# A change to a kernel

A Trainium2 kernel in Tile for eight cores. Each change is traced through the code before it is run; then its result is given, and at the end why.

## The inputs

The reference program's inputs, by name, type and shape, before any split over the cores:

~~~text
x: bfloat16 [32, 128, 64, 64]
L0_conv_kernels: bfloat16 [4, 128, 128, 3, 3]
L0_conv_fc_w: bfloat16 [4, 128]
L0_conv_fc_b: bfloat16 [4]
L1_attn_w_down: bfloat16 [16, 128]
L1_attn_b_down: bfloat16 [16]
L1_attn_in_proj_w: bfloat16 [48, 16]
L1_attn_in_proj_b: bfloat16 [48]
L1_attn_out_proj_w: bfloat16 [16, 16]
L1_attn_out_proj_b: bfloat16 [16]
L1_attn_w_up: bfloat16 [128, 16]
L1_attn_b_up: bfloat16 [128]
L1_attn_gate: bfloat16 [1]
L1_attn_ln_gamma: bfloat16 [128]
L1_attn_ln_beta: bfloat16 [128]
L1_ffn_W: bfloat16 [128, 128]
L1_ffn_V: bfloat16 [128, 128]
L1_ffn_gamma: bfloat16 [128]
L1_ffn_beta: bfloat16 [128]
~~~

## The kernel

This version passes the check below. Parts that the changes do not touch are left out, as marked.

~~~python
import numpy as np
import ml_dtypes
from concourse import mybir, bass
from concourse.libnrt import (
    PhysicalAddress,
    get_dma_mask_from_physical,
    logical_to_physical_core_id,
)
F32 = mybir.dt.float32
BF = mybir.dt.bfloat16
ACTF = mybir.ActivationFunctionType
ALU = mybir.AluOpType
NB, T = 4, 4096
WARM = 6
L = 8
HC = T // L // 2
def input_shard_spec():
    return {"x": (("core_a", "core_b", "hbm"), None, None, None)}
def _consts():
    p = np.arange(128)
    ident = np.eye(128)
    cen = np.eye(128) - 1.0 / 128
# ... lines 23 to 53 left out
    pm = ((p[:, None] // 16) % 2 == np.arange(2)[None, :]).astype(np.float64)
# ... lines 55 to 58 left out
def kernel(tc, ins, outs):
    nc = tc.nc
    out = outs[0]
    V, S, G, PE = nc.vector, nc.scalar, nc.gpsimd, nc.tensor
# ... lines 63 to 65 left out
    xbd = [nc.dram_tensor(f"xbd{b}", [4160, 16], BF) for b in range(NB)]
    sgd = [nc.dram_tensor(f"sgd{b}", [1, 4608], BF) for b in range(NB)]
    mnd = [nc.dram_tensor(f"mnd{b}", [1, 4608], BF) for b in range(NB)]
    r2d = [nc.dram_tensor(f"r2d{b}", [4, 17, 72], BF) for b in range(NB)]
    r3d = [nc.dram_tensor(f"r3d{b}", [4, 17, 72], BF) for b in range(NB)]
    def mm(o, l, r, start=True, stop=True, **kw):
        return PE.matmul(o, lhsT=l, rhs=r, start=start, stop=stop, **kw)
    with tc.sbuf_pool(name="cst", bufs=1) as cp, tc.sbuf_pool(name="big", bufs=1) as bp:
        xt = [bp.tile([128, T + 8], BF, name=f"xt{b}") for b in range(NB)]
        Z = bp.tile([128, NB * (32 + T) + 8], BF, name="Z")
# ... lines 76 to 80 left out
        cb = cp.tile([128, cbn.shape[1]], BF, name="cb")
        cf = cp.tile([128, cfn.shape[1]], F32, name="cf")
        nc.sync.dma_start(out=cb[:], in_=cbd[:, :])
        nc.sync.dma_start(out=cf[:], in_=cfd[:, :])
        ident, cen, bdm = cb[:, 0:128], cb[:, 128:256], cb[:, 256:384]
# ... lines 86 to 88 left out
        ga, rm, pm = cf[:, 0:128], cf[:, 128:132], cf[:, 132:134]
        def load(name, shape, src, q=None):
            t = cp.tile(shape, BF, name=name)
            (q or nc.sync).dma_start(out=t[:], in_=src)
            return t
        kern = cp.tile([128, 4, 1152], BF, name="kern")
        with nc.allow_non_contiguous_dma(reason="tiny weights"):
# ... lines 96 to 101 left out
            qk4 = cp.tile([4, 2, 4, 16], BF, name="qk4")
# ... lines 103 to 124 left out
        WA = cp.tile([128, 17], BF, name="WA")
        WUPr = cp.tile([128, 4, 128], BF, name="WUPr")
        WTL = cp.tile([128, 128], BF, name="WTL")
        MBD = cp.tile([128, 4, 128], BF, name="MBD")
        WV = cp.tile([128, 8, 22], BF, name="WV")
        wtT = cp.tile([128, 128], BF, name="wtT")
        wt = cp.tile([128, 128], F32, name="wt")
        vT = cp.tile([128, 128], BF, name="vT")
        sg = cp.tile([128, 1], F32, name="sg")
        shalf = cp.tile([128, 1], F32, name="shalf")
        epsc = cp.tile([128, 1], F32, name="epsc")
        V.memset(epsc[:], 1e-5)
        zrow = cp.tile([64, 16], BF, name="zrow")
# ... lines 138 to 140 left out
        zs = cp.tile([1, 512], BF, name="zs")
# ... lines 142 to 146 left out
        bnst = cp.tile([128, NB, 14, 6], F32, name="bnst")
        mbs = cp.tile([128, NB, 2], F32, name="mbs")
# ... lines 149 to 151 left out
        with ExitStack() as st:
# ... lines 153 to 160 left out
            NV = 3
            gps = [wk1.tile([128, 66 * 66 + 4], BF, name=f"gp{i}") for i in range(2)]
            SBS = [wk1.tile([128, 2, 1008], BF, name=f"SB{i}") for i in range(2)]
            VTs = [wk1.tile([128, 8, 144], BF, name=f"VT{i}") for i in range(NV)]
            VRs = [wk1.tile([128, 8, 32], BF, name=f"VR{i}") for i in range(NV)]
# ... lines 166 to 171 left out
            GRs = [wk1.tile([128, 192], BF, name=f"GR{i}") for i in range(NV)]
            R2s = [wk1.tile([72, 128], BF, name=f"R2{i}") for i in range(4)]
            for t_ in VTs + VRs + GRs + R2s:
                G.memset(t_[:], 0.0)
            def weights_a():
                wdT = wk1.tile([128, 16], BF, name="wdT")
                p = psM.tile([128, 512], F32, name="pm")
                mm(p[:, 0:16], wdn[:], ident[0:16, 0:16])
                V.tensor_copy(wdT[:], p[:, 0:16])
                p = psM.tile([128, 512], F32, name="pm")
# ... lines 182 to 184 left out
                qkR = wk1.tile([4, 2, 4, 8, 16], BF, name="qkR")
# ... lines 186 to 188 left out
                for h in range(4):
                    p = psM.tile([128, 512], F32, name="pm")
# ... lines 191 to 196 left out
                ipR = wk1.tile([16, 2, 8, 16], BF, name="ipR")
                for s_ in range(2):
                    V.tensor_copy(ipR[:, s_], ip16[:, 1 + s_].unsqueeze(1).to_broadcast([16, 8, 16]))
                bq = wk1.tile([16, 6], BF, name="bq")
                V.tensor_scalar(bq[:], hm[0:16, :], ipb[:, 0:1], None, ALU.mult)
                p = psM.tile([128, 512], F32, name="pm")
# ... lines 203 to 208 left out
            def weights_b():
# ... lines 210 to 213 left out
                wupTP = wk1.tile([16, 128], BF, name="wupTP")
                p = psM.tile([128, 512], F32, name="pm")
                mm(p[0:16, 0:128], wupn[:], cen)
                V.tensor_copy(wupTP[:], p[0:16, 0:128])
                opx = wk1.tile([16, 4, 32], BF, name="opx")
                V.memset(opx[:], 0.0)
                V.tensor_copy(opx[:, :, 0:16], opw[:].unsqueeze(1).to_broadcast([16, 4, 16]))
                p = psM.tile([128, 512], F32, name="pm")
                mm(p[0:16, 0:1], opwT[:], ip16b(wk1, V, ipb))
                ovec = wk1.tile([16, 1], BF, name="ovec")
                V.tensor_tensor(ovec[:], p[0:16, 0:1], opb[:], ALU.add)
                V.tensor_copy(opx[:, :, 16:17], ovec[:].unsqueeze(1).to_broadcast([16, 4, 1]))
                bupx = wk1.tile([128, 4, 32], BF, name="bupx")
                V.memset(bupx[:], 0.0)
                V.tensor_copy(bupx[:, :, 16:17], bup[:].unsqueeze(1).to_broadcast([128, 4, 1]))
                p = psM.tile([128, 512], F32, name="pm")
# ... lines 230 to 234 left out
                p = psM.tile([128, 512], F32, name="pm")
# ... lines 236 to 239 left out
                wT = wk1.tile([128, 128], BF, name="wT")
                p = psM.tile([128, 512], F32, name="pm")
                mm(p[:, 0:128], ffw[:], ident)
                V.tensor_copy(wT[:], p[:, 0:128])
                p = psM.tile([128, 512], F32, name="pm")
                mm(p[:, 0:128], cen, wT[:])
                V.tensor_copy(wtT[:], p[:, 0:128])
                p = psM.tile([128, 512], F32, name="pm")
                mm(p[:, 0:128], wT[:], cen)
                V.tensor_copy(wt[:], p[:, 0:128])
                p = psM.tile([128, 512], F32, name="pm")
                mm(p[:, 0:128], ffv[:], ident)
                V.tensor_copy(vT[:], p[:, 0:128])
            CV = {}
            def conv_stats(b, i):
                if i == 0:
                    CV[b] = wk.tile([128, 8, 6], F32, name="gst")
                V.bn_stats(CV[b][:, i, :], xt[b][:, 512 * i : 512 * i + 512])
            def prep_1(b):
                stt = CV[b]
                mv = wk3.tile([128, 2], F32, name="mv")
                V.bn_aggr(mv[:], stt[:])
                mq = wk.tile([128, 2], F32, name="mq")
                V.tensor_copy(mq[:, 0:1], mv[:, 0:1])
                V.scalar_tensor_tensor(mq[:, 1:2], mv[:, 0:1], mv[:, 0:1], mv[:, 1:2], ALU.mult, ALU.add)
                CV[b] = (mv, mq)
            def prep_2(b):
                mv, mq = CV[b]
                p = psM.tile([128, 512], F32, name="pm")
                mm(p[:, 0:2], ga, mq[:])
                gs = wk3.tile([128, 2], F32, name="gs")
                V.tensor_copy(gs[:], p[:, 0:2])
                sm = wk3.tile([128, 8], F32, name="sm")
                V.tensor_scalar(sm[:, 0:1], gs[:, 0:1], gs[:, 0:1], -1.0, ALU.mult, ALU.mult)
                V.tensor_tensor(sm[:, 0:1], sm[:, 0:1], gs[:, 1:2], ALU.add)
                CV[b] = (mv, gs, sm)
            def prep_3(b):
# ... lines 277 to 281 left out
                pb = wk.tile([128, 128], BF, name="pb")
# ... lines 283 to 293 left out
            def prep_4(b):
                g_, sm, pb = CV[b]
                p = psM.tile([128, 512], F32, name="pm")
                mm(p[:, 4:8], pb[:], fcw[:])
                cz = wk.tile([128, 12], F32, name="cz")
                V.tensor_tensor(cz[:, 0:4], p[:, 4:8], fcb[:], ALU.add)
                CV[b] = (g_, sm, cz)
            def prep_5(b):
                g_, sm, cz = CV[b]
                S.activation(cz[:, 4:8], cz[:, 0:4], ACTF.Exp, scale=-1.0)
                V.tensor_scalar(cz[:, 4:8], cz[:, 4:8], 1.0, None, ALU.add)
                V.reciprocal(cz[:, 4:8], cz[:, 4:8])
                V.tensor_reduce(sm[:, 4:5], cz[:, 4:8], mybir.AxisListType.X, ALU.max)
                V.tensor_scalar(cz[:, 4:8], cz[:, 4:8], sm[:, 4:5], None, ALU.subtract)
            def prep_6(b):
                g_, sm, cz = CV[b]
                S.activation(cz[:, 8:12], cz[:, 4:8], ACTF.Exp)
                V.tensor_reduce(sm[:, 5:6], cz[:, 8:12], mybir.AxisListType.X, ALU.add)
                V.reciprocal(sm[:, 5:6], sm[:, 5:6])
                V.tensor_scalar(cz[:, 8:12], cz[:, 8:12], sm[:, 5:6], None, ALU.mult)
                ck = wk1.tile([128, 4, 128], BF, name="ck")
                for k in range(4):
                    V.tensor_scalar(ck[:, k, :], ident, cz[:, 8 + k : 9 + k], None, ALU.mult)
                CV[b] = (g_, ck)
            def conv_wd(b, u):
                if u == 0:
                    CV[b] = (*CV[b], wk.tile([128, 9, 128], BF, name="wd"))
                g_, ck, wd = CV[b]
                kv = kern[:].rearrange("p k (i t) -> p k i t", t=9)
                t0, t1 = ((0, 4), (4, 8), (8, 9))[u]
                p = psM.tile([128, 512], F32, name="pm")
                for ti, tap in enumerate(range(t0, t1)):
                    for k in range(4):
                        mm(p[:, 128 * ti : 128 * ti + 128], kv[:, k, :, tap], ck[:, k, :], k == 0, k == 3)
                V.tensor_copy(wd[:, t0:t1, :].rearrange("p a b -> p (a b)"), p[:, 0 : 128 * (t1 - t0)])
            def conv_half(b, u):
                blk, hf = u // 2, u % 2
                x_ = xt[b]
                g_, ck, wd = CV[b]
                if hf == 0:
                    alt = b == 1 and blk < 4 and blk % 2 == 1
                    CV[b, "p"] = psM.tile([128, 512], F32, name="pm") if alt else pc.tile([128, 512], F32, name="pconv")
                p = CV[b, "p"]
# ... lines 337 to 345 left out
                if hf == 1:
                    V.tensor_tensor(x_[:, 512 * blk : 512 * blk + 512], p[:], x_[:, 512 * blk : 512 * blk + 512], ALU.add)
            def conv_first(k):
                g_, ck, wd = CV[0]
                p = psM.tile([128, 512], F32, name="pm") if k % 2 else pc.tile([128, 512], F32, name="pconv")
                for tap in range(9):
# ... lines 352 to 357 left out
                    )
                cs = slice(512 * k, 512 * k + 512)
                V.tensor_tensor(xt[0][:, cs], p[:], xt[0][:, cs], ALU.add)
            def batch_tiles(b, o):
                o.A = wk1.tile([128, 32, 18], F32, name="A")
                o.sb = SBS[b % 2]
                o.ot, o.kv, o.es, o.vs, o.ln, o.sq, o.po, o.us = {}, {}, {}, {}, {}, {}, {}, {}
            def ln1_sq(b, o, k0, k1):
                x_ = xt[b]
                n = k1 - k0
                sq = wk.tile([128, 1280], BF, name="sq")
                for i in range(0, n, 5):
                    m = min(5, n - i)
                    xs = x_[:, 128 * (k0 + i) : 128 * (k0 + i + m)]
                    G.tensor_tensor(sq[:, 128 * i : 128 * (i + m)], xs, xs, ALU.mult)
                o.sq[k0] = sq
            def ln1_mm(b, o, k0, k1):
                x_ = xt[b]
                n = k1 - k0
                sq = o.sq[k0]
                p = psM.tile([128, 512], F32, name="pm")
                for i in range(n):
                    tk = 128 * (k0 + i)
                    mm(p[:, 18 * i : 18 * i + 17], x_[:, tk : tk + 128], WA[:])
                    mm(p[:, 18 * i + 17 : 18 * i + 18], sq[:, 128 * i : 128 * i + 128], onec)
                V.tensor_copy(o.A[:, k0:k1].rearrange("p i c -> p (i c)"), p[:, 0 : 18 * n])
            def fin_1(b, o):
                A = o.A
                vr = wk.tile([128, 32], F32, name="vr")
                V.tensor_tensor(vr[:], A[:, :, 16], A[:, :, 16], ALU.mult)
                V.tensor_tensor(vr[:], A[:, :, 17], vr[:], ALU.subtract)
                o.vr = vr
            def fin_2(b, o):
                A, vr = o.A, o.vr
                lv = wk.tile([128, 32], F32, name="lv")
                S.activation(lv[:], vr[:], ACTF.Ln, bias=epsc[:, 0:1])
                rho = wk.tile([128, 32], F32, name="rho")
                S.activation(rho[:], lv[:], ACTF.Exp, scale=-0.5)
                sig = wk.tile([128, 64], BF, name="sig")
                S.activation(sig[:, 0:32], lv[:], ACTF.Exp, scale=0.5)
                XB = wk1.tile([128, 32, 16], BF, name="XB")
                V.tensor_tensor(A[:, :, 0:16], A[:, :, 0:16], rho[:].unsqueeze(2).to_broadcast([128, 32, 16]), ALU.mult)
                V.tensor_tensor(XB[:], A[:, :, 0:16], bdn[:].unsqueeze(1).to_broadcast([128, 32, 16]), ALU.add)
                nc.sync.dma_start(out=xbd[b][0:4096, :].rearrange("(k p) d -> p k d", p=128), in_=XB[:])
                V.tensor_copy(sig[:, 32:64], A[:, :, 16])
                o.sig = sig
            def fin_3(b, o):
                sig = o.sig
                o.fp = wk.tile([128, 1008], BF, name="fp")
                o.fe = wk.tile([128, 1008], BF, name="fe")
                o.fo = wk.tile([128, 1008], BF, name="fo")
                o.fpr = wk.tile([128, 7, 8, 16], BF, name="fpr")
                p = psM.tile([128, 512], F32, name="pm")
                mm(p[0:64, 0:128], sig[:], ident)
                sgt = wk.tile([64, 128], BF, name="sgt")
                V.tensor_copy(sgt[:], p[0:64, 0:128])
                nc.sync.dma_start(out=sgd[b][0, 0:4096].rearrange("(k p) -> k p", p=128), in_=sgt[0:32])
                nc.sync.dma_start(out=mnd[b][0, 0:4096].rearrange("(k p) -> k p", p=128), in_=sgt[32:64])
                for r in range(4):
                    for par in range(2):
                        t0 = 1008 * r + 72 * par
                        nc.sync.dma_start(
                            out=o.fp[32 * r + 16 * par : 32 * r + 16 * par + 16, :].rearrange("p (m d) -> p m d", d=16),
                            in_=xbd[b][t0 : t0 + 1008, :].rearrange("(m j) d -> j m d", j=16),
                        )
                for r in range(4):
                    for par in range(2):
                        t0 = 1008 * r + 72 * par
                        nc.sync.dma_start(
                            out=o.sb[32 * r : 32 * r + 17, par, :], in_=sgd[b][:, t0 : t0 + 1008].to_broadcast([17, 1008])
                        )
                for par in range(2):
                    nc.sync.dma_start(
                        out=o.sb[21:128:32, par, :],
                        in_=mnd[b][0, 72 * par : 72 * par + 4032].rearrange("(r c) -> r c", c=1008),
                    )
                for h in range(2):
                    cs = slice(0, 576) if h == 0 else slice(576, 1008)
                    w0, nw = (0, 4) if h == 0 else (4, 3)
                    V.tensor_scalar(o.fe[:, cs], o.fp[:, cs], pm[:, 0:1], None, ALU.mult)
                    V.tensor_scalar(o.fo[:, cs], o.fp[:, cs], pm[:, 1:2], None, ALU.mult)
                    G.tensor_copy(
                        o.fpr[:, w0 : w0 + nw],
                        o.fp[:, cs].rearrange("p (w c) -> p w c", c=144)[:, :, 128:144].unsqueeze(2).to_broadcast([128, nw, 8, 16]),
                    )
            ROUNDS = [[(0, 0), (0, 1), (1, 0)], [(1, 1), (2, 0), (2, 1)], [(3, 0), (3, 1), None]]
            cnt = [0]
            def kv_step(b, o, w):
                c0 = 144 * w
                vi = cnt[0] % NV
                cnt[0] += 1
                VT, VR = VTs[vi], VRs[vi]
                fp = o.fp
                pg = psM.tile([128, 512], F32, name="pm")
                for h in range(3):
                    mm(pg[:, 144 * h : 144 * h + 144], MBD[:, h, :], fp[:, c0 : c0 + 144])
                Gs = wk3.tile([128, 4, 144], BF, name="Gs")
                if cnt[0] % 2:
                    V.tensor_copy(Gs[:, 0:3].rearrange("p a b -> p (a b)"), pg[:, 0:432])
                else:
                    S.copy(Gs[:, 0:3].rearrange("p a b -> p (a b)"), pg[:, 0:432])
                pv = psM.tile([128, 512], F32, name="pm")
                wvf = WV[:].rearrange("p a b -> p (a b)")
                mm(pv[:, 352:496], MBD[:, 3, :], fp[:, c0 : c0 + 144])
                mm(pv[:, 0:176], fp[:, c0 : c0 + 128], wvf)
                mm(pv[:, 176:352], o.fpr[:, w].rearrange("p a b -> p (a b)"), wvf)
                V.tensor_copy(Gs[:, 3], pv[:, 352:496])
                GsR = GRs[vi]
                G.tensor_copy(GsR[:, 64:128].rearrange("p (h c) -> p h c", c=16), Gs[:, :, 128:144])
                pvv = pv[:, 0:352].rearrange("p (m s c) -> p m s c", m=2, c=22)
                ee = wk3.tile([128, 2, 8, 6], BF, name="ee")
                S.activation(ee[:].rearrange("p m s c -> p (m s) c"), pv[:, 0:352].rearrange("p (a c) -> p a c", c=22)[:, :, 16:22], ACTF.Exp)
                V.tensor_tensor(VR[:, :, 16:22], ee[:, 1], remm.rearrange("p (s c) -> p s c", c=6), ALU.mult)
                V.tensor_tensor(
                    VT[:].rearrange("p s (h c) -> p s h c", c=36)[:, :, :, 0:4],
                    pvv[:, 0, :, 0:16].rearrange("p s (h c) -> p s h c", c=4),
                    ee[:, 0, :, 1:5].unsqueeze(3).to_broadcast([128, 8, 4, 4]), ALU.mult,
                )
                V.tensor_tensor(
                    VR[:, :, 0:16].rearrange("p s (h c) -> p s h c", c=4),
                    pvv[:, 1, :, 0:16].rearrange("p s (h c) -> p s h c", c=4),
                    VR[:, :, 17:21].unsqueeze(3).to_broadcast([128, 8, 4, 4]), ALU.mult,
                )
                V.tensor_copy(VT[:, :, 17:117:33], ee[:, 0, :, 1:5])
                V.tensor_copy(VT[:, :, 16:22:5], ee[:, 0, :, 0:6:5])
                o.kv[w] = (Gs, GsR, VT, VR)
            def s_round(b, o, w, rd):
                c0 = 144 * w
                Gs, GsR, VT, VR = o.kv[w]
                fe, fo = o.fe, o.fo
                ps = psS.tile([128, 4, 512], F32, name="ps")
                for k, it in enumerate(ROUNDS[rd]):
                    if it is not None:
                        h, par = it
                        f = fo if par else fe
                        for r in range(4):
                            rs = slice(32 * r, 32 * r + 32)
                            mv_ = f[rs, c0 : c0 + 144].rearrange("p (t d) -> p d t", d=16)
                            mm(ps[:, r, 144 * k : 144 * k + 144], Gs[rs, h, 0:128], mv_)
                    else:
                        for par in range(2):
                            f = fo if par else fe
                            for r in range(4):
                                rs = slice(32 * r, 32 * r + 32)
                                mv_ = f[rs, c0 : c0 + 144].rearrange("p (t d) -> p d t", d=16)
                                mm(ps[:, r, 144 * k : 144 * k + 144], GsR[rs, 64 - 64 * par : 192 - 64 * par], mv_, par == 0, par == 1)
                e = ep.tile([128, 4, 432], BF, name="e")
                S.activation(e[:], ps[:, :, 0:432], ACTF.Exp)
                o.es[w, rd] = e
            def av_part(b, o, w, rds):
                Gs, GsR, VT, VR = o.kv[w]
                if 0 in rds:
                    o.po[w] = psM.tile([128, 512], F32, name="pm")
                po = o.po[w]
                for rd in rds:
                    e = o.es.pop((w, rd))
                    for k, it in enumerate(ROUNDS[rd]):
                        for par in range(2):
                            if it is not None and it[1] != par:
                                continue
                            for r in range(4):
                                ev = e[:, r, 144 * k : 144 * k + 144]
                                wt_ = VR[:, 2 * r + par, :] if it is None else VT[:, 2 * r + par, 32 * it[0] : 32 * it[0] + 32]
                                mm(
                                    po[32 * r : 32 * r + 32, 144 * par : 144 * par + 144], wt_, ev,
                                    rd == 0 and k == 0, it is None and par == 1, skip_group_check=True,
                                )
            def ot_a(b, o, w):
                c0 = 144 * w
                po = o.po.pop(w)
                OTs = wk.tile([128, 2, 144], BF, name="OTs")
                V.tensor_tensor(OTs[:], po[:, 0:288].rearrange("p (q c) -> p q c", q=2), o.sb[:, :, c0 : c0 + 144], ALU.mult)
                o.pd = OTs[:].rearrange("p q c -> p (q c)")
            def ot_b(b, o, w):
                OTf = o.pd
                pd = psM.tile([128, 512], F32, name="pm")
                mm(pd[:, 0:288], dsel, OTf)
                ld = wk1.tile([128, 288], F32, name="ld")
                S.activation(ld[:], pd[:, 0:288], ACTF.Ln)
                RB = wk.tile([128, 288], BF, name="RB")
                S.activation(RB[:], ld[:], ACTF.Exp, scale=-1.0)
                OT = (wk if w == 0 else wk4).tile([128, 2, 144], BF, name="OT0" if w == 0 else "OT")
                V.tensor_tensor(OT[:].rearrange("p q c -> p (q c)"), OTf, RB[:], ALU.mult)
                if w == 0:
                    V.tensor_scalar(OT[0:32, 0, 0:72], OT[0:32, 0, 0:72], 2.0, None, ALU.mult)
                if w == 6:
                    V.tensor_scalar(OT[96:128, 0, 72:144], OT[96:128, 0, 72:144], 2.0, None, ALU.mult)
                o.ot[w] = OT
            def gview(x_, off, g):
                nk = 2 if g == 3 else 4
                v = x_[:, off + 72 : off + 4104].rearrange("p (r t) -> p r t", t=1008)
                return v[:, :, 288 * g : 288 * g + 72 * nk].rearrange("p r (k c) -> p k r c", c=72)
            def up_sum(b, o, w, q):
                if w == 6 and q == 1:
                    return
                us = wk.tile([128, 72], BF, name="us")
                ev = o.ot[w][:, 0, 72:144] if q == 0 else o.ot[w + 1][:, 0, 0:72]
                E_ = G if b < NB - 1 or w < 5 else V
                E_.tensor_tensor(us[:], ev, o.ot[w][:, 1, 72 * q : 72 * q + 72], ALU.add)
                o.us[w, q] = us
            def up_blk(b, o, w, q):
                g, k0 = w // 2, 2 * (w % 2)
                if k0 == 0 and q == 0:
                    o.vs[g] = wk3.tile([128, 5, 4, 72], BF, name="vs")
                vs = o.vs[g]
                ot = o.ot[w]
                xg = gview(xt[b], 0, g)
                if True:
                    pu = psM.tile([128, 512], F32, name="pm")
                    ext = w == 0 and q == 0
                    if w < 6 or q == 0:
                        us = o.us.pop((w, q))
                    if ext:
                        mm(pu[:, 288:360], WUPr[:, 0, :], ot[:, 0, 0:72], True, True, skip_group_check=True)
                    for r in range(4):
                        pr = pu[:, 72 * r : 72 * r + 72]
                        if w == 6 and r == 3:
                            if q == 0:
                                mm(pr, WUPr[:, r, :], ot[:, 0, 72:144], True, True, skip_group_check=True)
                            else:
                                mm(pr, WTL[:], ot[:, 1, 72:144], True, True, skip_group_check=True)
                            continue
                        if w < 6 or q == 0:
                            mm(pr, WUPr[:, r, :], us[:], True, True, skip_group_check=True)
                        else:
                            mm(pr, WUPr[:, r + 1, :], o.ot[0][:, 0, 0:72], True, False, skip_group_check=True)
                            mm(pr, WUPr[:, r, :], ot[:, 1, 72:144], False, True, skip_group_check=True)
                    V.tensor_tensor(vs[:, k0 + q], pu[:, 0:288].rearrange("p (r c) -> p r c", c=72), xg[:, k0 + q], ALU.add)
                    if ext:
                        V.tensor_tensor(vs[:, 4, 0, :], pu[:, 288:360], xt[b][:, 0:72], ALU.add)
            def gdim(g):
                nk = 2 if g == 3 else 4
                nr = 17 if g == 0 else 4 * nk
                return nk, nr, 72 * nr
            def ln_b1(b, o, g):
                nk, nr, n = gdim(g)
                vf = o.vs[g][:].rearrange("p k r c -> p (k r c)")
                sq = wk1.tile([128, 1224], BF, name="sq2")
                V.tensor_tensor(sq[:, 0:n], vf[:, 0:n], vf[:, 0:n], ALU.mult)
                o.ln[g] = sq
            def ln_b2(b, o, g):
                nk, nr, n = gdim(g)
                sq = o.ln[g]
                p = psM.tile([128, 512], F32, name="pm")
                for k in range(nk):
                    mm(p[0:72, 32 + 4 * k : 36 + 4 * k], o.ot[2 * g + k // 2][:, 1, 72 * (k % 2) : 72 * (k % 2) + 72], s4[:, 0:4])
                if g == 0:
                    mm(p[0:72, 48:49], o.ot[0][:, 0, 0:72], s4[:, 4:5])
                for k in range(nr):
                    mm(p[0:72, k : k + 1], sq[:, 72 * k : 72 * k + 72], onec)
                e1 = wk.tile([72, 2, 17], F32, name="e1")
                V.tensor_copy(e1[:, 0, 0:nr], p[0:72, 0:nr])
                V.tensor_copy(e1[:, 1, 0:nr], p[0:72, 32 : 32 + nr])
                V.tensor_tensor(e1[:, 1, 0:nr], e1[:, 1, 0:nr], e1[:, 1, 0:nr], ALU.mult)
                V.scalar_tensor_tensor(e1[:, 0, 0:nr], e1[:, 1, 0:nr], 1e-5, e1[:, 0, 0:nr], ALU.mult, ALU.add)
                o.ln[g] = e1
            def ln_b3(b, o, g):
                nk, nr, n = gdim(g)
                e1 = o.ln[g]
                S.activation(e1[:, 0, 0:nr], e1[:, 0, 0:nr], ACTF.Ln)
                r2 = R2s[g % 2]
                S.activation(r2[:, 0:nr], e1[:, 0, 0:nr], ACTF.Exp, scale=-0.5)
            def rows_out(b, o, g, r2, dr):
                nk, nr, n = gdim(g)
                p = psM.tile([128, 512], F32, name="pm")
                mm(p[:, 0:72], r2[:], ident[0:72, 0:72])
                rr = wk.tile([32, 72], BF, name="rr")
                V.tensor_copy(rr[0:nr], p[0:nr, 0:72])
                nc.sync.dma_start(out=dr[b][g, 0:nr, :], in_=rr[0:nr])
                rb = wk3.tile([128, 5, 4, 72], BF, name="rb")
                nc.sync.dma_start(
                    out=rb[:].rearrange("p k r c -> p (k r c)")[:, 0:n],
                    in_=dr[b][g].rearrange("k p -> (k p)").unsqueeze(0)[:, 0:n].to_broadcast([128, n]),
                )
                o.ln[g] = rb
            def ln_b4(b, o, g):
                rows_out(b, o, g, R2s[g % 2], r2d)
            def ln_c(b, o, g):
                x_ = xt[b]
                nk, nr, n = gdim(g)
                vs = o.vs[g]
                vf = vs[:].rearrange("p k r c -> p (k r c)")
                rb = o.ln[g][:].rearrange("p k r c -> p (k r c)")
                V.tensor_tensor(vf[:, 0:n], vf[:, 0:n], rb[:, 0:n], ALU.mult)
                V.tensor_scalar(vf[:, 0:n], vf[:, 0:n], lng[:, 0:1], lnb[:, 0:1], ALU.mult, ALU.add)
                sq = wk.tile([128, 5, 4, 72], BF, name="sq3")
                xg = gview(x_, 0, g)
                E_ = G if b < NB - 1 else V
                for k in range(0, nk, 2):
                    E_.tensor_tensor(xg[:, k : k + 2], xg[:, k : k + 2], vs[:, k : k + 2], ALU.add)
                if g == 0:
                    E_.tensor_tensor(x_[:, 0:72], x_[:, 0:72], vs[:, 4, 0, :], ALU.add)
                for k in range(0, nk, 2):
                    E_.tensor_tensor(sq[:, k : k + 2], xg[:, k : k + 2], xg[:, k : k + 2], ALU.mult)
                if g == 0:
                    E_.tensor_tensor(sq[:, 4, 0, :], x_[:, 0:72], x_[:, 0:72], ALU.mult)
                o.ln[g] = sq
            def ln_d1(b, o, g):
                x_ = xt[b]
                nk, nr, n = gdim(g)
                sqf = o.ln[g][:].rearrange("p k r c -> p (k r c)")
                xg = gview(x_, 0, g)
                p = psM.tile([128, 512], F32, name="pm")
                for k in range(nr):
                    xr = xg[:, k // 4, k % 4, :] if k < 4 * nk else x_[:, 0:72]
                    mm(p[0:72, k : k + 1], xr, onec)
                for k in range(nr):
                    mm(p[0:72, 32 + k : 33 + k], sqf[:, 72 * k : 72 * k + 72], onec)
                e2 = wk.tile([72, 2, 17], F32, name="e2")
                V.tensor_copy(e2[:, 0, 0:nr], p[0:72, 0:nr])
                V.tensor_tensor(e2[:, 0, 0:nr], e2[:, 0, 0:nr], e2[:, 0, 0:nr], ALU.mult)
                V.tensor_tensor(e2[:, 0, 0:nr], p[0:72, 32 : 32 + nr], e2[:, 0, 0:nr], ALU.subtract)
                o.ln[g] = e2
            def ln_d2(b, o, g):
                nk, nr, n = gdim(g)
                e2 = o.ln[g]
                S.activation(e2[:, 1, 0:nr], e2[:, 0, 0:nr], ACTF.Ln, bias=epsc[0:72, 0:1])
                r3 = R2s[2 + g % 2]
                S.activation(r3[:, 0:nr], e2[:, 1, 0:nr], ACTF.Exp, scale=-0.5)
            def ln_d3(b, o, g):
                rows_out(b, o, g, R2s[2 + g % 2], r3d)
            def ln_e1(b, o, g):
                x_ = xt[b]
                nk, nr, n = gdim(g)
                rb = o.ln[g]
                z0 = (32 + T) * b + 32
                zg = gview(Z, z0, g)
                V.tensor_tensor(zg, gview(x_, 0, g), rb[:, 0:nk], ALU.mult)
                if g == 0:
                    V.tensor_tensor(Z[:, z0 : z0 + 72], x_[:, 0:72], rb[:, 4, 0, :], ALU.mult)
            def ln_e2(b, o, g, k):
                z0 = (32 + T) * b + 32
                zg = gview(Z, z0, g)
                p = psM.tile([128, 512], F32, name="pm")
                mm(p[:, 0:288], wtT[:], zg[:, k], True, True)
                ncol = 288
                if g == 0 and k == 0:
                    mm(p[:, 288:360], wtT[:], Z[:, z0 : z0 + 72], True, True, skip_group_check=True)
                    ncol = 360
                elif g == 3 and k == 1:
                    ncol = 280
                V.bn_stats(bnst[:, b, 4 * g + k, :], p[:, 0:ncol])
                if g == 3 and k == 1:
                    mb_ = wk.tile([128, 2], F32, name="mvb")
                    V.bn_aggr(mb_[:], bnst[:, b])
                    V.tensor_copy(mbs[:, b, 0:1], mb_[:, 0:1])
                    V.scalar_tensor_tensor(mbs[:, b, 1:2], mb_[:, 0:1], mb_[:, 0:1], mb_[:, 1:2], ALU.mult, ALU.add)
            CH = [(0, 10), (10, 19), (19, 28), (28, 32)]
            ob = {}
            for b in range(NB):
                ob[b] = K()
            bg = {}
            def at(n, f, *a):
                bg.setdefault(n, []).append((f, a))
            def run(n):
                for f, a in bg.pop(n, []):
                    f(*a)
            def plan_conv(b):
                o, f0 = ob[b], 21 * (b - 1) - 24
                if b > 1:
                    for i in range(8):
                        at(f0 + i, conv_stats, b, i)
                    for i, f in enumerate(PREP):
                        at(f0 + 8 + i, f, b)
                    for u in range(3):
                        at(f0 + 14 + u, conv_wd, b, u)
                at(f0 + 16, batch_tiles, b, o)
                for u in range(16):
                    at(f0 + 17 + u, conv_half, b, u)
                for c, (q, m) in enumerate(((23, 26), (27, 30), (31, 33), (33, 35))):
                    at(f0 + q, ln1_sq, b, o, *CH[c])
                    at(f0 + m, ln1_mm, b, o, *CH[c])
                at(f0 + 35, fin_1, b, o)
                at(f0 + 36, fin_2, b, o)
                at(f0 + 37, fin_3, b, o)
            def plan_ln(b):
                o = ob[b]
                for w in range(7):
                    f = 3 * (7 * b + w + 3) if w < 6 else 21 * b + 26
                    at(f - 1, up_sum, b, o, w, 0)
                    at(f, up_sum, b, o, w, 1)
                    at(f, up_blk, b, o, w, 0)
                    at(f + 1, up_blk, b, o, w, 1)
                    if w % 2 == 0 and w < 6:
                        continue
                    g, f = w // 2, f + 1
                    lag = (0, 2, 3, 4, 6, 11, 12, 13, 15, 16) if b < NB - 1 else (0, 1, 2, 3, 5, 7, 8, 9, 11, 12)
                    for d, fn in zip(lag, (ln_b1, ln_b2, ln_b3, ln_b4, ln_c, ln_d1, ln_d2, ln_d3, ln_e1)):
                        at(f + d, fn, b, o, g)
                    for k in range(gdim(g)[0]):
                        at(f + lag[-1] + k, ln_e2, b, o, g, k)
            for i in range(8):
                conv_stats(0, i)
            for f in (prep_1, prep_2, prep_3, prep_4, prep_5, prep_6):
                f(0)
            for u in range(3):
                conv_wd(0, u)
            weights_a()
            batch_tiles(0, ob[0])
            PREP = (prep_1, prep_2, prep_3, prep_4, prep_5, prep_6)
            for k in range(8):
                conv_first(k)
                c = {2: 0, 4: 1, 6: 2, 7: 3}.get(k)
                if c is not None:
                    ln1_sq(0, ob[0], *CH[c])
                    ln1_mm(0, ob[0], *CH[c])
                if k == 0:
                    for i in range(8):
                        conv_stats(1, i)
                for i in {1: (0,), 2: (1, 2), 3: (3,), 4: (4,), 5: (5,)}.get(k, ()):
                    PREP[i](1)
            fin_1(0, ob[0])
            fin_2(0, ob[0])
            fin_3(0, ob[0])
            for u in range(3):
                conv_wd(1, u)
            weights_b()
            for b in range(1, NB):
                plan_conv(b)
            for b in range(NB):
                plan_ln(b)
            for n in sorted(k for k in bg if k < 0):
                run(n)
            NS = 7 * NB
            with tc.manual_schedule(engines={mybir.EngineType.PE, mybir.EngineType.Activation}):
                kv_step(0, ob[0], 0)
                for n in range(NS + 1):
                    cur = (n // 7, ob[n // 7], n % 7) if n < NS else None
                    prv = ((n - 1) // 7, ob[(n - 1) // 7], (n - 1) % 7) if 0 < n <= NS else None
                    nxt = ((n + 1) // 7, ob[(n + 1) // 7], (n + 1) % 7) if n + 1 < NS else None
                    if cur:
                        s_round(*cur, 0)
                    if prv:
                        av_part(*prv, (2,))
                        ot_a(*prv)
                    run(3 * n)
                    if cur:
                        s_round(*cur, 1)
                    if nxt:
                        kv_step(*nxt)
                    run(3 * n + 1)
                    if prv:
                        ot_b(*prv)
                    if cur:
                        s_round(*cur, 2)
                        av_part(*cur, (0, 1))
                    run(3 * n + 2)
            for n in sorted(bg):
                run(n)
        mine = cp.tile([128, 2], F32, name="mine")
        V.tensor_reduce(mine[:], mbs[:].rearrange("p b f -> p f b"), mybir.AxisListType.X, ALU.add)
        every = cp.tile([128, 8, 2], F32, name="every")
        with tc.collective(replica_groups=[list(range(8))], shared_outs=[every[:]], sems=1) as cc:
            (recv,) = cc.sems
            inc = cc.remote_dma_broadcast_einops(every[:], mine[:], remote_sem=recv, repeat="R p f -> S p R f")
            cc.wait_inc(recv, inc, acquire=[every[:]])
        tot = cp.tile([128, 2], F32, name="tot")
        V.tensor_reduce(tot[:], every[:].rearrange("p r f -> p f r"), mybir.AxisListType.X, ALU.add)
        V.tensor_scalar(tot[:], tot[:], 1.0 / 32, None, ALU.mult)
        bnv = cp.tile([128, 4], F32, name="bnv")
        V.tensor_scalar(bnv[:, 0:1], tot[:, 0:1], tot[:, 0:1], -1.0, ALU.mult, ALU.mult)
        V.tensor_tensor(bnv[:, 0:1], bnv[:, 0:1], tot[:, 1:2], ALU.add)
        S.activation(bnv[:, 1:2], bnv[:, 0:1], ACTF.Ln, bias=epsc[:, 0:1])
        S.activation(bnv[:, 1:2], bnv[:, 1:2], ACTF.Exp, scale=-0.5)
        V.tensor_tensor(bnv[:, 1:2], bnv[:, 1:2], bng[:], ALU.mult)
        V.tensor_scalar(bnv[:, 2:3], tot[:, 0:1], bnv[:, 1:2], -1.0, ALU.mult, ALU.mult)
        V.tensor_tensor(bnv[:, 2:3], bnv[:, 2:3], bnb[:], ALU.add)
        wsb = cp.tile([128, 128], BF, name="wsb")
        V.tensor_scalar(wsb[:], wt[:], bnv[:, 1:2], None, ALU.mult)
        wsT = cp.tile([128, 128], BF, name="wsT")
# ... lines 828 to 831 left out
        ) as psY:
            RX = [rxp.tile([128, 7, T], BF, name=f"RX{i}") for i in range(2)]
            p = psY.tile([128, 512], F32, name="pw")
            mm(p[:, 0:128], wsb[:], ident)
            V.tensor_copy(wsT[:], p[:, 0:128])
            Zc = Z[:, 0 : NB * (32 + T)].rearrange("p (b c l) -> p b c l", b=NB, l=L)
            for b in range(NB):
                Ys = [ys.tile([128, T // 2], BF, name=f"Y{h}") for h in range(2)]
                Yc = [y_[:].rearrange("p (c l) -> p c l", l=L) for y_ in Ys]
                prev = []
                for h in range(2):
                    y0 = yp.tile([128, HC], BF, name=f"yw{h}")
                    V.memset(y0[:], 0.5)
                    prev.append(y0[:])
                for l in range(-WARM, L):
                    for h in range(2):
                        c0 = 32 // L + HC * h
                        p = psY.tile([128, 512], F32, name=f"py{h}")
# ... lines 850 to 854 left out
                        else:
                            y0 = yp.tile([128, HC], BF, name=f"yw{h}")
                            dst = y0[:]
                        S.activation(dst, p[:, 0:HC], ACTF.Sigmoid, bias=bnv[:, 2:3])
                        if l == -1 and h == 0:
                            V.memset(y0[:, 0:1], 0.0)
                        prev[h] = dst
                for h in range(2):
                    hs = slice(2048 * h, 2048 * h + 2048)
                    V.tensor_tensor(xt[b][:, hs], xt[b][:, hs], Ys[h][:], ALU.add)
            NPC = {0: 4, 1: 2, 2: 2, 3: 2}
            items = []
            for b in range(NB):
                items.append((b, 0, 1, slice(0, T)))
                n = T // NPC[b]
                items += [(b, 1, 7, slice(n * k, n * k + n)) for k in range(NPC[b])]
            tiles = [r_[:] for r_ in RX]
            ov = out.rearrange("(q b) c h w -> b c q (h w)", b=NB)
            def nbits(m):
                return bin(m).count("1")
            with tc.collective(replica_groups=[list(range(8))], shared_outs=tiles, sems=len(items) + 2) as cc:
                go = {2: cc.sems[len(items)], 3: cc.sems[len(items) + 1]}
                for arm in tc.SwitchCoreId([mybir.EngineType.Pool, mybir.EngineType.SP], n=128):
# ... lines 878 to 883 left out
                    if rank != 0:
                        seen = set()
                        for i, (b, q0, q1, c) in enumerate(items):
                            if not q0 <= rank - 1 < q1:
                                continue
                            if b in go and b not in seen:
                                seen.add(b)
                                cc.wait_inc(go[b], nbits(fr0[rank]), block_collective=True)
                            cc.remote_dma(
                                out_ap=RX[b % 2][:, rank - 1, c], in_ap=xt[b][:, c], remote_sem=cc.sems[i],
                                pid=pas[0].pnc, routing_id=pas[0].rid, dma_engine_mask=to0[rank],
                            )
                    else:
                        cc.wait_entry_barrier(synchronizes=tiles)
                        for i, (b, q0, q1, c) in enumerate(items):
                            if q0 == 0:
                                for h in range(2 if b == 0 else 1):
                                    hs = slice(2048 * h, 2048 * h + 2048) if b == 0 else slice(0, T)
                                    nc.sync.dma_start(out=ov[b, :, 0, hs], in_=xt[b][:, hs])
                            r_ = RX[b % 2][:, q0:q1, c]
                            cc.wait_inc(cc.sems[i], sum(nbits(m) for m in to0[q0 + 1 : q1 + 1]), acquire=[r_])
                            nc.sync.dma_start(out=ov[b, :, q0 + 1 : q1 + 1, c], in_=r_)
                            if c.stop == T and q1 == 7 and b + 2 in go:
                                for q in range(1, 8):
                                    cc.remote_sem_update(
# ... lines 909 to 911 left out
def ip16b(sp, V, ipb):
    t = sp.tile([16, 1], BF, name="bv")
    V.tensor_copy(t[:], ipb[:, 2:3])
    return t[:]
~~~

## The check

Each version is built for the chip and then run in the instruction-level simulator with its race detector on. The run must end, and the outputs must be finite and agree with the reference within bounds. A version can fail by a data race, a semaphore race, a deadlock, NaN or inf, wrong values, a read of memory that it has not written, or a refusal by the build. The simulator fills memory that was never written with NaN and refuses most reads of bytes that still belong to an earlier tile. Tile gives a tile its slot at its first write; tiles of one tag take their slots in the order in which the code first writes them, while other ready work may be reordered; a deadlock over slots is found when the kernel is built. The race detector takes semaphore waits and drains, with what follows from them, as order. Queue order serves between TensorE's matmuls and transposes, except in the row-tile case below; on another engine it does not order a compute instruction's write after an earlier compute instruction's read, whatever the distance. It also counts as data races, when nothing orders them, two engines on one PSUM bank and 32-partition quadrant, reads included; two matmuls from different row tiles of one tiling mode into one bank and quadrant; and two Pool instructions in which different Q7 cores both read or both write the same 16 partitions, the cores being counted from each operand's start partition. A wait on an engine's compute instruction covers its earlier compute instructions. Most reads of SBUF or PSUM bytes last written under another tensor's name are refused, padding included.

## Change 1, to the kernel above

~~~diff
--- before.py
+++ after.py
@@ -434,8 +434,11 @@
                 for h in range(2):
                     cs = slice(0, 576) if h == 0 else slice(576, 1008)
                     w0, nw = (0, 4) if h == 0 else (4, 3)
-                    V.tensor_scalar(o.fe[:, cs], o.fp[:, cs], pm[:, 0:1], None, ALU.mult)
-                    V.tensor_scalar(o.fo[:, cs], o.fp[:, cs], pm[:, 1:2], None, ALU.mult)
+                    for f_, q_ in ((o.fe, 0), (o.fo, 1)):
+                        if b == 0:
+                            S.activation(f_[:, cs], o.fp[:, cs], ACTF.Copy, scale=pm[:, q_ : q_ + 1])
+                        else:
+                            V.tensor_scalar(f_[:, cs], o.fp[:, cs], pm[:, q_ : q_ + 1], None, ALU.mult)
                     G.tensor_copy(
                         o.fpr[:, w0 : w0 + nw],
                         o.fp[:, cs].rearrange("p (w c) -> p w c", c=144)[:, :, 128:144].unsqueeze(2).to_broadcast([128, nw, 8, 16]),
@@ -630,6 +633,33 @@
                     in_=dr[b][g].rearrange("k p -> (k p)").unsqueeze(0)[:, 0:n].to_broadcast([128, n]),
                 )
                 o.ln[g] = rb
+            def bcast(r2, k, use):
+                p = psM.tile([128, 512], F32, name="pm") if k % 2 else pc.tile([128, 512], F32, name="pconv")
+                for r in range(4):
+                    mm(p[:, 72 * r : 72 * r + 72], r2[:, 4 * k + r : 4 * k + r + 1].to_broadcast([72, 128]), ident[0:72, 0:72])
+                use(k, p[:, 0:288].rearrange("p (r c) -> p r c", c=72))
+            def last_c(b, o, g):
+                x_ = xt[b]
+                nk, nr, n = gdim(g)
+                vs = o.vs[g]
+                xg = gview(x_, 0, g)
+                sq = wk.tile([128, 5, 4, 72], BF, name="sq3")
+                def use(k, p):
+                    V.tensor_tensor(vs[:, k], vs[:, k], p, ALU.mult)
+                    V.tensor_scalar(vs[:, k], vs[:, k], lng[:, 0:1], lnb[:, 0:1], ALU.mult, ALU.add)
+                    V.tensor_tensor(xg[:, k], xg[:, k], vs[:, k], ALU.add)
+                    S.activation(sq[:, k], xg[:, k], ACTF.Square)
+                for k in range(nk):
+                    bcast(R2s[g % 2], k, use)
+                o.ln[g] = sq
+            def last_e(b, o, g):
+                zg = gview(Z, (32 + T) * b + 32, g)
+                xg = gview(xt[b], 0, g)
+                def use(k, p):
+                    V.tensor_tensor(zg[:, k], xg[:, k], p, ALU.mult)
+                    ln_e2(b, o, g, k)
+                for k in range(gdim(g)[0]):
+                    bcast(R2s[2 + g % 2], k, use)
             def ln_b4(b, o, g):
                 rows_out(b, o, g, R2s[g % 2], r2d)
             def ln_c(b, o, g):
@@ -697,11 +727,13 @@
                 elif g == 3 and k == 1:
                     ncol = 280
                 V.bn_stats(bnst[:, b, 4 * g + k, :], p[:, 0:ncol])
-                if g == 3 and k == 1:
-                    mb_ = wk.tile([128, 2], F32, name="mvb")
-                    V.bn_aggr(mb_[:], bnst[:, b])
-                    V.tensor_copy(mbs[:, b, 0:1], mb_[:, 0:1])
-                    V.scalar_tensor_tensor(mbs[:, b, 1:2], mb_[:, 0:1], mb_[:, 0:1], mb_[:, 1:2], ALU.mult, ALU.add)
+                if g == 3 and k == 1 and b < NB - 1:
+                    bn_fin(b)
+            def bn_fin(b):
+                mb_ = wk.tile([128, 2], F32, name="mvb")
+                V.bn_aggr(mb_[:], bnst[:, b])
+                V.tensor_copy(mbs[:, b, 0:1], mb_[:, 0:1])
+                V.scalar_tensor_tensor(mbs[:, b, 1:2], mb_[:, 0:1], mb_[:, 0:1], mb_[:, 1:2], ALU.mult, ALU.add)
             CH = [(0, 10), (10, 19), (19, 28), (28, 32)]
             ob = {}
             for b in range(NB):
@@ -713,7 +745,7 @@
                 for f, a in bg.pop(n, []):
                     f(*a)
             def plan_conv(b):
-                o, f0 = ob[b], 21 * (b - 1) - 24
+                o, f0 = ob[b], 21 * (b - 1) - (22 if b == 1 else 24)
                 if b > 1:
                     for i in range(8):
                         at(f0 + i, conv_stats, b, i)
@@ -742,6 +774,10 @@
                         continue
                     g, f = w // 2, f + 1
                     lag = (0, 2, 3, 4, 6, 11, 12, 13, 15, 16) if b < NB - 1 else (0, 1, 2, 3, 5, 7, 8, 9, 11, 12)
+                    if b == NB - 1 and g >= 2:
+                        for d, fn in enumerate((ln_b1, ln_b2, ln_b3, last_c, ln_d1, ln_d2, last_e)):
+                            at(f + d, fn, b, o, g)
+                        continue
                     for d, fn in zip(lag, (ln_b1, ln_b2, ln_b3, ln_b4, ln_c, ln_d1, ln_d2, ln_d3, ln_e1)):
                         at(f + d, fn, b, o, g)
                     for k in range(gdim(g)[0]):
@@ -781,29 +817,33 @@
             NS = 7 * NB
             with tc.manual_schedule(engines={mybir.EngineType.PE, mybir.EngineType.Activation}):
                 kv_step(0, ob[0], 0)
-                for n in range(NS + 1):
-                    cur = (n // 7, ob[n // 7], n % 7) if n < NS else None
-                    prv = ((n - 1) // 7, ob[(n - 1) // 7], (n - 1) % 7) if 0 < n <= NS else None
+                for n in range(NS):
+                    cur = (n // 7, ob[n // 7], n % 7)
+                    prv = ((n - 1) // 7, ob[(n - 1) // 7], (n - 1) % 7) if n else None
                     nxt = ((n + 1) // 7, ob[(n + 1) // 7], (n + 1) % 7) if n + 1 < NS else None
-                    if cur:
-                        s_round(*cur, 0)
+                    s_round(*cur, 0)
                     if prv:
                         av_part(*prv, (2,))
                         ot_a(*prv)
                     run(3 * n)
-                    if cur:
-                        s_round(*cur, 1)
+                    s_round(*cur, 1)
                     if nxt:
                         kv_step(*nxt)
                     run(3 * n + 1)
                     if prv:
                         ot_b(*prv)
-                    if cur:
-                        s_round(*cur, 2)
-                        av_part(*cur, (0, 1))
+                    s_round(*cur, 2)
+                    av_part(*cur, (0, 1))
                     run(3 * n + 2)
-            for n in sorted(bg):
-                run(n)
+            lst = (NB - 1, ob[NB - 1], 6)
+            av_part(*lst, (2,))
+            ot_a(*lst)
+            ot_b(*lst)
+            late = [(n, f, a) for n in sorted(bg) for f, a in bg.pop(n)]
+            crit = [t for t in late if t[1] in (up_sum, up_blk) or t[2][2] >= 2]
+            for n, f, a in crit + [t for t in late if t not in crit]:
+                f(*a)
+            bn_fin(NB - 1)
         mine = cp.tile([128, 2], F32, name="mine")
         V.tensor_reduce(mine[:], mbs[:].rearrange("p b f -> p f b"), mybir.AxisListType.X, ALU.add)
         every = cp.tile([128, 8, 2], F32, name="every")
~~~

### Trace

1. Hunks in order.
 - fin_3: for b == 0, `fe`/`fo` are written by ScalarE Copy with `scale=pm[:, q_:q_+1]`.
 - New `bcast`, `last_c`, `last_e`: tags `pm` (psM), `pconv` (pc), `sq3`; they read R2s and write vs, xt, Z.
 - `ln_e2`: the aggregation moves to `bn_fin`; batch 3 calls it at the end.
 - `plan_conv`: f0 for b = 1 goes from -24 to -22.
 - `plan_ln`: b = 3, g >= 2 take a seven-stage chain.
 - Main loop: trip n = 28 is removed; its `av_part`, `ot_a`, `ot_b` now follow the manual block, and the late list is sorted into `crit` and the rest.

2. fin_3. `pm` is `cf[:, 132:134]`, F32, so each scale is [128,1] in SBUF. The Trainium skill's ScalarE page allows per-partition pointers for scale and says an ACTIVATE computes func(scale*in+bias). With Copy this is fp times the 0/1 mask. Columns 0..575 and 576..1007 cover all 1008. `fp` comes from the DMAs printed above it, under its own name. The calls for b = 0 run before the manual block. No fault appears in the operands.

3. f0 = -22 for b = 1. batch_tiles falls at -6, conv_half u at -5+u (-5..10), ln1_sq at 1, 5, 9, 11, ln1_mm at 4, 8, 11, 13, and fin_1/2/3 at 13, 14, 15. kv_step(1, w=0) is emitted in trip n = 6 after run(18), so fin_3 at 15 precedes it. Does tag A (wk1) clash with batch 2? batch_tiles(2) is at 13, before fin_2(1) at 14, but its slot comes at the first write, ln1_mm(2) at 23. That closes it. conv_wd(2) starts at 11 and conv_half(1) ends at 10, so CV and wd do not cross.

4. Does the held psM tile of conv_half(1) deadlock? blk 3 has u = 6 at n = 1 and u = 7 at n = 2. In trip 0 the order is kv_step(nxt), run(1) opening the conv tile, s_round, `av_part(*cur, (0, 1))` opening po, then run(2) finishing the conv tile. Two pm tiles are live. kv_step's pg and pv readers are already emitted. blk 1 lies at -3 and -2, with nothing between. From blk 4 on pc is used, one tile at a time. Two slots suffice; the pool's size is left out, but any po already needs a second slot for run(3n+2).

5. Loop end. The last trip, n = 27, has cur = (3,6) and ends with run(83). `lst` then gives av_part round 2, ot_a and ot_b, the calls removed from n = 28. po was started by `rd == 0 and k == 0` inside the loop; the tail accumulates with start False and stops at par 1. Matmuls on one tile keep their recorded dependencies. OT(6) is now written before runs 84 and 85. ln_b2(3, g=1) is at 83, so OT 2 and 3 are finished; OT 4, 5, 6 are live, as before. up_sum(4, q=1) at 84 reads ot[5], made in trip 27.

6. Late list for b = 3: up_blk w=4 at 84, 85; w=5 at 87, 88; w=6 at 89, 90. g=2: 88 b1, 89 b2, 90 b3, 91 last_c, 92 d1, 93 d2, 94 last_e. g=3: the same from 90 to 96. At 88 and 90 up_blk was inserted before ln_b1, and sorting by n keeps insertion order. Every argument tuple has w or g at index 2. Batch 2 leaves ln_e1(g=3) at 84 and ln_e2 up to 86, all with g >= 2, hence in `crit` and in order; g=2 k=3 at 86 comes before g=3 k=1, whose call runs bn_fin(2).

7. Do reordered items mix up R2s? Not critical: g=0 d2 (84), d3 (85), e1, e2; g=1 b3 (84), b4 (85) and onward. Each write of R2s and its reader sit on the same side of the split: g=0 writes R2s[2] at d2 and reads it at d3, both late; g=1 likewise with R2s[1] and later R2s[3]. g=2 writes and reads R2s[0] and R2s[2] wholly in `crit`, g=3 R2s[1] and R2s[3]. g=0's own R2s[0] use ended at 79. The data pairs stay right.

8. Does that reuse make a slot cycle? e1(g=1) is written at 83 and released by ln_b3(1), which must follow last_c(3)'s reads of R2s[1]; that needs e1(3). e1(2) releases its slot at ln_b3(2), before e1(3) is written, so two slots suffice when slots come from a free pool. e2(g=0), written at 83 and read at 84, waits likewise on g=2's last_e; e2(2) goes at d2(2), then e2(3) takes that slot. One slot would deadlock. The pool lines are left out; pools wk, wk1, wk3 and wk4 are separate, which points to two for wk without proving it. vs: vs[1] lives until the late ln_c(1), with vs[2] and vs[3] beside it, three. Earlier batches also reach three: at 21b+30, vs[2] is read until 31 and vs[3] until 33 while the next vs[0] opens. Some doubt stays with those sizes.

9. bcast. lhsT is one column of r2, [72,1] broadcast to [72,128] with step 0; rhs is `ident[0:72, 0:72]`; the output is 128 by 72. Result[i, j] = r2[j, 4k+r], the row vector wanted. The TensorE page's step range for fast weight load includes 0. Four matmuls each with start clear the bank's bits, but none accumulates afterwards, and data is not cleared. 288 F32 columns fit one bank. K = 72 starts at partition 0, as in rows_out. VectorE reads p only after them by Tile's tracking.

10. last_c and last_e. For g=2 nk = 4, for g=3 nk = 2; vs[:, k] and xg[:, k] are [128,4,72], matching p. Only one input is in PSUM. Column 4k+r matches ln_b2's `sq[:, 72 * k ...]` order over (k r). sq receives exactly the 4*nk rows ln_d1 reads. Values equal rows_out's bf16 rows, without the DRAM trip. The g=0 extra block is not needed. g=3 also writes the eight columns beyond T, as ln_e1 did through the same gview; `ncol = 280` excludes them. Square writes bf16 to SBUF, legal on ScalarE.

11. PSUM in last_e: k even uses pc, k odd psM, and ln_e2 takes another pm after the multiply reads p. Conv work ended at n = 50, so pconv is free.

12. bn_fin(3) runs after all late items; bnst indices 4g+k cover 0..13. mbs[:, 3] is written before the tensor_reduce. No remaining reader of the old call exists.

13. Weighing: no ordering, shape or value fault was found. The riskiest access is the reuse of R2s[1] and R2s[2] across the split while e1 and e2 are held; `crit + [t for t in late if t not in crit]` keeps each write with its reader, and e1(2)/e2(2) free a slot first. Forecast: a pass, with a slot deadlock at build as the leading alternative.

Verdict before the run: it passes the check (chance of passing: 80 in 100).

### Result

The version passed the check.

## Why change 1 passed

A near version read memory that it had not written, or went out of bounds:

~~~text
concourse.bass_interp.WorkerFailure: Worker process crashed during simulation: 1 (exit code 1), 2 (exit code 1), 3 (exit code 1), 4 (exit code 1), 5 (exit code 1), 6 (exit code 1), 7 (exit code 1), 8 (exit code 1)
Worker 1 raised RuntimeError: Attempt to read data for sbuf tensor bnst_187 (id: 46) accessed memory that's partially uninitialized
(The other workers' errors are in this exception's `raised`, and on stderr.)
~~~

From that version to this one:

~~~diff
--- before.py
+++ after.py
@@ -728,9 +728,11 @@
                     ncol = 280
                 V.bn_stats(bnst[:, b, 4 * g + k, :], p[:, 0:ncol])
-                if g == 3 and k == 1:
-                    mb_ = wk.tile([128, 2], F32, name="mvb")
-                    V.bn_aggr(mb_[:], bnst[:, b])
-                    V.tensor_copy(mbs[:, b, 0:1], mb_[:, 0:1])
-                    V.scalar_tensor_tensor(mbs[:, b, 1:2], mb_[:, 0:1], mb_[:, 0:1], mb_[:, 1:2], ALU.mult, ALU.add)
+                if g == 3 and k == 1 and b < NB - 1:
+                    bn_fin(b)
+            def bn_fin(b):
+                mb_ = wk.tile([128, 2], F32, name="mvb")
+                V.bn_aggr(mb_[:], bnst[:, b])
+                V.tensor_copy(mbs[:, b, 0:1], mb_[:, 0:1])
+                V.scalar_tensor_tensor(mbs[:, b, 1:2], mb_[:, 0:1], mb_[:, 0:1], mb_[:, 1:2], ALU.mult, ALU.add)
             CH = [(0, 10), (10, 19), (19, 28), (28, 32)]
             ob = {}
@@ -842,4 +844,5 @@
             for n, f, a in crit + [t for t in late if t not in crit]:
                 f(*a)
+            bn_fin(NB - 1)
         mine = cp.tile([128, 2], F32, name="mine")
         V.tensor_reduce(mine[:], mbs[:].rearrange("p b f -> p f b"), mybir.AxisListType.X, ALU.add)
~~~

The place most likely to break is batch 3's statistics. `crit` holds the late items of groups 2 and 3, and they run before the late items of groups 0 and 1. For batch 3, `ln_e2` of group 0 is planned at 88 to 91 and of group 1 at 94 to 97. The loop stops at `run(83)`, so all eight calls are late and follow `crit`. Group 3's last `ln_e2` writes entry 13 inside `crit`, while entries 0 to 7 of `bnst[:, 3]` are still unwritten.

The near version aggregated right there, in `if g == 3 and k == 1:`, reading all fourteen entries with `V.bn_aggr(mb_[:], bnst[:, b])`. Its message names `bnst_187` as "partially uninitialized"; it does not name the entries, but 0 to 7 follow from the order.

The passing version guards that call with `b < NB - 1` and calls `bn_fin(NB - 1)` after the whole late list. Batch 2 may still aggregate inside `ln_e2`: its group 0 and 1 work is done before 83, and its group 2 entry 11 is written ahead of group 3's last. The deciding rule comes from the code's order together with the check's refusal of unwritten reads. A read traced before its writer takes no dependency on it.

On a chip. No chip run of this version is shown, and a pass in the simulator leaves that open.

The trace in hindsight. Step 12 decided it: `bn_fin(3)` follows all late items and entries 0..13 are covered. It did not say that the old place would have read entries 0 to 7 too early, and step 13 ranked the `R2s` reuse as riskier, although the near version's failure was in `bnst`. Step 8's slot counts for `e1`, `e2` and `vs` rested on left-out pool lines and a guess of two for `wk`; the pass settles that no slot cycle arises. Step 4's psM size was also unseen and is settled the same way.

To carry over. When a list of deferred work is reordered by group, look for a finishing step triggered by one group's last item that reads what all groups write. Check that it now comes after every writer.
